# A change to a kernel

A Trainium2 kernel in Tile for eight cores. Each change is traced through the code before it is run; then its result is given, and at the end why.

## The inputs

From the reference program:

~~~python
kernel_name = 'mk_vit_tower_d1_tok_img768_r4_b78b77'
~~~

The reference program's inputs, by name, type and shape, before any split over the cores:

~~~text
x: bfloat16 [64, 12, 224, 224]
L0_tok_channel_weights: bfloat16 [12, 192]
L0_attn_Wqkv_w: bfloat16 [192, 576]
L0_attn_Wqkv_b: bfloat16 [576]
L0_attn_sel_w: bfloat16 [192, 2]
L0_attn_sel_b: bfloat16 [2]
L0_attn_out_w: bfloat16 [192, 192]
L0_attn_out_b: bfloat16 [192]
L0_attn_temperature: bfloat16 [1]
L0_ffn_in_weight: bfloat16 [768, 192]
L0_ffn_in_bias: bfloat16 [768]
L0_ffn_out_weight: bfloat16 [768, 192]
~~~

## The kernel

This version passes the check below. Parts that the changes do not touch are left out, as marked.

~~~python
import ml_dtypes
import numpy as np
import concourse.bass as bass
from concourse import mybir
from concourse.replica_groups import get_cc_xor_peer_info
BF = mybir.dt.bfloat16
F32 = mybir.dt.float32
U32 = mybir.dt.uint32
AF = mybir.ActivationFunctionType
OP = mybir.AluOpType
AX = mybir.AxisListType
PSUM = bass.MemoryType.PSUM
GROUPS = (2, 3, 3)
NB = 8
E = 192
HID = 768
NT = 196
NH = 12
TOP = 14
EPS = 1e-5
UNITS = [(g, m, 1) for g, n in enumerate(GROUPS) for m in range(n)]
NEG = -3.0e38
def input_shard_spec():
    return {"x": (("core_a", "core_b", "hbm"), None, None, None)}
class Consts:
    def __init__(self, np_dtype, rows):
        self.parts, self.at, self.width, self.np_dtype, self.rows = [], {}, 0, np_dtype, rows
    def add(self, name, a):
        a = np.asarray(a, np.float32)
        full = np.zeros((self.rows, a.shape[1]), np.float32)
        full[: a.shape[0]] = a
        self.at[name] = (self.width, a.shape)
        self.parts.append(full)
        self.width += a.shape[1]
    def load(self, nc, pool, dt, name, eng):
        arr = np.concatenate(self.parts, 1).astype(self.np_dtype)
        dram = nc.inline_tensor(arr)
        self.tile = pool.tile([self.rows, self.width], dt, name=name)
        eng.dma_start(out=self.tile[:], in_=dram[:, :])
    def __getitem__(self, name):
        o, (p, w) = self.at[name]
        return self.tile[:p, o:o + w]
def make_consts():
    bf = ml_dtypes.bfloat16
    cb = Consts(bf, 128)
    cb.add("S1", np.arange(112)[:, None] // 8 == np.arange(28)[None, :])
    ind = np.zeros((128, 14))
    for j in range(14):
        lo = j * 16 if j < 7 else 16 + (j - 7) * 16
        ind[lo:lo + 16, j] = 1
    cb.add("ind", ind)
    cb.add("mask7", np.arange(84)[:, None] // 12 == np.arange(7)[None, :])
    hm = np.arange(96)[:, None] // 16 == np.arange(6)[None, :]
    cb.add("hmq", 0.25 * hm)
    cb.add("hm12", np.concatenate([np.arange(96)[:, None] // 16 + 6 * a == np.arange(12)[None, :] for a in range(2)], 1))
    cb.add("ident", np.eye(128))
    cb.add("iota", 1 + np.tile(np.concatenate([np.arange(0, 196, 2), np.arange(1, 196, 2)])[None], (128, 1)))
    cs = Consts(bf, 13)
# ... lines 59 to 79 left out
    e[0, 12] = 1
    cs.add("e12", e)
    cs.add("ones", np.ones((8, 128)))
    cf = Consts(np.float32, 98)
    cf.add("identf", np.eye(98))
    cf.add("tok", 1 + 2 * np.arange(98)[:, None] + np.arange(2)[None, :])
    cf.add("bmask", np.eye(8))
    return cb, cs, cf
BIAS = 0.006
MODE = (0, 2, 1)
TICK = 3.4133
PHASE = 8.5
SEEN = 5000
WARM = 5.2
LAST = 30
GAP = 0.4
PATIENCE = 5
STAGE = {
    "pool": (10, 0, 174),
    "expand": (0, 161, 194),
    "features": (0, 127, 188),
    "masks": (281, 149, 177),
    "softmax": (165, 195, 196),
    "selected": (176, 202, 184),
    "unselected": (160, 182, 202),
    "dense": (201, 199, 280),
    "output": (218, 269, 367),
    "weights": (208, 88, 65),
}
def P(stage, g):
    return STAGE[stage][g]
class Stream:
    def __init__(self, gen, prio, t):
        self.gen, self.prio, self.ready = gen, prio, t
        self.want = next(gen)
class Interleave:
    LAT = 0.25
    SAME = 0.13
    def __init__(self, pools):
        self.engine, self.events, self.streams, self.table = {}, {}, [], None
        self.free = {k: [(0.0, i) for i in range(n)] for k, n in pools.items()}
        self.released, self.signalled, self.now = [], [], 0.0
        self.sent = []
        self.counted, self.filler, self.picked = {}, None, None
    def spawn(self, gen, prio):
        self.streams.append(Stream(gen, prio, self.now))
    def release(self, pool, idx):
        self.released.append((pool, idx))
    def signal(self, ev):
        self.signalled.append(ev)
    def start(self, s):
        eng, dur, o = s.want
        t = s.ready
        for ev in o.get("need", ()):
            if ev not in self.events:
                return None
            t = max(t, self.events[ev])
        t = max(t, o.get("at", 0.0))
        if "acq" in o:
            if not self.free[o["acq"]]:
                return None
            t = max(t, min(self.free[o["acq"]])[0])
        if isinstance(dur, dict):
            s.eng = min(dur, key=lambda e: max(t, self.engine.get(e, 0.0)) + dur[e])
            s.dur = dur[s.eng]
        else:
            s.eng, s.dur = eng, dur
        if s.eng:
# ... lines 148 to 155 left out
    def rate(self, t):
        k = int((t + PHASE) / TICK)
        if self.counted.get(k - 1, 0.0) < 3060:
            return 1200.0
        return 2400.0 if self.counted.get(k - 2, 0.0) < 3060 else 1950.0
    def passed(self, t, cols):
        k = int((t + PHASE) / TICK)
        self.counted[k] = self.counted.get(k, 0.0) + cols
    def keep_warm(self, until):
        t, n = self.engine.get("PE", 0.8), 0
        while until - t > GAP:
            if t > WARM and (self.counted.get(int((t + PHASE) / TICK), 0.0) > SEEN or t > LAST):
                t += 0.1
            else:
                n += 1
                self.passed(t, 256)
# ... lines 172 to 178 left out
    def run(self):
        while self.streams:
# ... lines 181 to 190 left out
            eng, dur, o = s.eng, s.dur, s.want[2]
            self.picked = eng
            if eng == "PE":
                t = self.keep_warm(t)
# ... lines 195 to 205 left out
            if eng:
                self.engine[eng] = end
            self.now = end + (self.LAT if eng else 0.0)
            try:
                s.want = s.gen.send(send)
                s.ready = end if s.want[2].get("chain") or not eng else end + (self.SAME if s.want[0] == eng else self.LAT)
            except StopIteration:
                self.streams.remove(s)
# ... lines 214 to 220 left out
def pe(n, cols, rows=128):
    t = Pass(n * max(0.0265, cols / 1600.0 + 0.0025))
    t.n, t.cols, t.rows = n, cols, rows
    return t
def dve(cols, n=1):
    return n * (0.07 + cols / 960.0)
def act(cols, n=1):
    return n * (0.055 + cols / 1200.0)
def pool_(cols, n=1):
    return n * (0.12 + cols / 600.0)
def kernel(tc, ins, outs):
# ... lines 232 to 236 left out
    V, A, G, T = nc.vector, nc.scalar, nc.gpsimd, nc.tensor
    pid = nc.sync.partition_id()
    cb, cs, cf = make_consts()
    NG = len(GROUPS)
    bases = [sum(GROUPS[:i]) for i in range(NG)]
    XB = 4
    with tc.sbuf_pool(name="x", bufs=1) as xp, tc.sbuf_pool(name="w", bufs=1) as wp, \
            tc.tile_pool(name="ps", bufs=1, space=PSUM) as pp:
        def bank(i, shape, dt=F32):
            return pp.tile(shape, dt, name=f"b{i}")
        spare = wp.tile([128, 640], BF, name="spare")
# ... lines 248 to 250 left out
        def load_x(m):
            xt[m] = xp.tile([112, 12, 448], BF, name=f"x{m % XB}")
            nc.sync.dma_start(out=xt[m][:], in_=xv[:, m * 12:(m + 1) * 12, :])
        load_x(0)
        cw = wp.tile([12, E], BF, name="cw")
# ... lines 256 to 259 left out
        selw = wp.tile([96, 2, 2], BF, name="selw")
        G.dma_start(out=selw[:], in_=selw_d.rearrange("(a p) t -> p a t", p=96))
        sc_b = wp.tile([128, 3], BF, name="sc_b")
        G.dma_start(out=sc_b[:, 0:2], in_=selb_d.rearrange("(o t) -> o t", o=1).broadcast_to([128, 2]))
        G.dma_start(out=sc_b[:, 2:3], in_=temp_d.rearrange("(o t) -> o t", o=1).broadcast_to([128, 1]))
        wqkv = wp.tile([96, 2, 608], BF, name="wqkv")
        G.memset(wqkv[:, :, 576:608], 0.0)
        w1 = wp.tile([128, 6, E], BF, name="w1")
        w2 = wp.tile([128, 6, E], BF, name="w2")
        wo = wp.tile([96, 2, E], BF, name="wo")
# ... lines 270 to 273 left out
        b1 = wp.tile([128, 6], BF, name="b1")
        G.dma_start(out=b1[:], in_=b1_d.rearrange("(p a) -> p a", p=128))
        bqkv = wp.tile([96, 6], BF, name="bqkv")
        G.dma_start(out=bqkv[:], in_=bqkv_d.rearrange("(a p) -> p a", p=96))
        bo = wp.tile([1, E], BF, name="bo")
        G.dma_start(out=bo[:], in_=bo_d.rearrange("(o t) -> o t", o=1))
        for m in range(1, XB):
            load_x(m)
        mhalf = wp.tile([128, 8], F32, name="mhalf")
        G.memset(mhalf[:], -0.5)
        gds, T2s, exs, prs = [], [], [], []
        for i in range(4):
            t = wp.tile([128, 6, 2, 226], BF, name=f"gd_{i}")
            G.memset(t[:, :, :, 196:226], 0.0)
            gds.append(t)
        for i in range(3):
            t = wp.tile([84, 424], BF, name=f"ex_{i}")
# ... lines 291 to 293 left out
        for i in range(2):
            t = wp.tile([128, 2, 4, 128], BF, name=f"h1_{i}")
            G.memset(t[:, :, :, 84:128], 0.0)
            h1s.append(t)
        for i, n in enumerate(GROUPS):
            t = wp.tile([84, n * 392 + 64], BF, name=f"E_{i}")
            G.memset(t[:, n * 392:], 0.0)
            Es.append(t)
            t = wp.tile([98, n, 2, 13], F32, name=f"pr_{i}")
            V.memset(t[:, :, :, 12:13], EPS)
            prs.append(t)
            t = wp.tile([128, n, 226], BF, name=f"T2_{i}")
            G.memset(t[:, :, 196:226], 0.0)
            T2s.append(t)
            t = wp.tile([98, n, 2, 128], BF, name=f"TT_{i}")
# ... lines 309 to 314 left out
            t = wp.tile([98, n, 2, 4, 32], BF, name=f"TC_{i}")
# ... lines 316 to 318 left out
            t = wp.tile([128, 3, n, TOP], BF, name=f"CT_{i}")
            V.memset(t[:], 0.0)
            CTs.append(t)
            t = wp.tile([97, 2, n * TOP], BF, name=f"lnT_{i}")
            V.memset(t[96:97, :, :], 1.0)
            lnTs.append(t)
            bds.append(wp.tile([n, n, TOP], BF, name=f"bd_{i}"))
            t = wp.tile([n * TOP, n, 226], BF, name=f"ST_{i}")
            G.memset(t[:, :, 196:226], 0.0)
            STs.append(t)
            t = wp.tile([n, 128], BF, name=f"iw_{i}")
            V.memset(t[:], -1.0)
            iws.append(t)
            for m0 in range(0, n, 2):
                nn = min(2, n - m0)
                t = wp.tile([128, nn * 168 + 44], BF, name=f"U_{i}_{m0}")
                V.memset(t[:], 0.0)
                Us[i, m0] = t
        rv = wp.tile([98, 8, NB, 2 * E], BF, name="rv")
        og = rv[:, 0].rearrange("p m (k e) -> p m k e", k=2)
        ov = out.rearrange("(r b) (p k) e -> p r b (k e)", r=8, k=2)
        il = Interleave({"b": 8, "h1": 2, "gd": 4, "ex": 3})
        def filler(i, n):
            t = bank(i, [128, 512])
            for _ in range(n):
                T.matmul(out=t[:, 0:256], lhsT=spare[:, 0:128], rhs=spare[:, 128:384], start=True, stop=True)
        il.filler = filler
        def either(a, v):
            return {"Act": act(a), "DVE": dve(v)}
        def evac(out, in_, scale=None):
            if il.picked == "Act":
                if scale is None:
                    A.copy(out=out, in_=in_)
                else:
                    A.activation(out=out, in_=in_, func=AF.Copy, scale=scale)
            elif scale is None:
                V.tensor_copy(out=out, in_=in_)
            else:
                V.tensor_scalar(out=out, in0=in_, scalar1=scale, scalar2=None, op0=OP.mult)
        W = {}
        def channel_weights():
            cwm = wp.tile([12, 2], F32, name="cwm")
# ... lines 361 to 363 left out
            cwcf = wp.tile([12, E], F32, name="cwcf")
            V.tensor_scalar(out=cwcf[:], in0=cw[:], scalar1=cwm[:, 1:2], scalar2=None, op0=OP.subtract)
            cwc = wp.tile([12, E], BF, name="cwc")
# ... lines 367 to 372 left out
            cTf = wp.tile([96, 2, 12], F32, name="cTf")
            V.tensor_copy(out=cTf[:], in_=pt[:])
            cT = wp.tile([96, 2, 2, 12], BF, name="cT")
            V.tensor_copy(out=cT[:, :, 0, :], in_=cTf[:])
            V.tensor_tensor(out=cT[:, :, 1, :], in0=cTf[:], in1=cT[:, :, 0, :], op=OP.subtract)
            dsel = wp.tile([96, 2], F32, name="dsel")
# ... lines 379 to 389 left out
            mq = wp.tile([12, 13], F32, name="mq")
            V.tensor_scalar(out=mq[:, 0:12], in0=pq[:, 0:12], scalar1=1.0 / E, scalar2=None, op0=OP.mult)
            V.tensor_copy(out=mq[:, 12:13], in_=pq[:, 12:13])
            w3s = wp.tile([12, 50], BF, name="w3s")
            V.memset(w3s[:, 25:37], 0.0)
            V.tensor_copy(out=w3s[:, 0:12], in_=cb["ident"][0:12, 0:12])
# ... lines 396 to 402 left out
            w3 = wp.tile([84, 50], BF, name="w3")
            V.tensor_copy(out=w3[:], in_=p3[:])
            sc = wp.tile([128, 3], F32, name="sc")
# ... lines 406 to 412 left out
        def setup():
            for (i, m0), t in Us.items():
                nn = min(2, GROUPS[i] - m0)
                yield "DVE", 0.25, dict(at=8.0)
                V.tensor_scalar(out=t[96:128, 0:nn * 168].rearrange("p (m h j) -> p m h j", m=nn, h=12), in0=cb["ident"][96:128, 96:96 + TOP].unsqueeze(1).unsqueeze(1).to_broadcast([32, nn, 12, TOP]),
                                scalar1=-100.0, scalar2=None, op0=OP.mult)
        def ffn_weights():
            cTp = wp.tile([97, 2, 128], BF, name="cTp")
            w1b = wp.tile([128, 6, 97], BF, name="w1b")
            w1t = wp.tile([97, 2, HID], BF, name="w1t")
            wf1 = wp.tile([128, HID], BF, name="wf1")
            wres = wp.tile([128, 193], BF, name="wres")
            wresn = wp.tile([83, E], BF, name="wresn")
# ... lines 426 to 464 left out
        def attention_weights():
            aq = wp.tile([96, 2, 13], F32, name="aq")
            ak = wp.tile([96, 2, 12], F32, name="ak")
            av = wp.tile([96, 2, 32], BF, name="av")
            akm = wp.tile([96, 2, 6, 12], F32, name="akm")
            avm = wp.tile([96, 2, 12, 32], BF, name="avm")
            gh = wp.tile([13, 2, 144], BF, name="gh")
            gflat = wp.tile([45, 12 * 45 + 83], BF, name="gbig")
            gbig = gflat[:, 0:540].rearrange("p (h c) -> p h c", h=12)
            fh = wp.tile([128, 3, E], BF, name="fh")
# ... lines 475 to 492 left out
            il.release("b", i)
            yield "Pool", 2.5, {}
            G.tensor_copy(out=aq[:, :, 12], in_=bqkv[:, 0:2])
            G.tensor_copy(out=av[:, :, 12], in_=bqkv[:, 4:6])
            for hc in range(2):
                G.tensor_tensor(out=akm[:, hc], in0=ak[:, hc, :].unsqueeze(1).to_broadcast([96, 6, 12]),
                                in1=cb["hmq"].unsqueeze(2).to_broadcast([96, 6, 12]), op=OP.mult)
            for hc in range(2):
                G.tensor_tensor(out=avm[:, hc], in0=av[:, hc, :].unsqueeze(1).to_broadcast([96, 12, 32]),
                                in1=cb["hm12"][:, hc * 12:hc * 12 + 12].unsqueeze(2).to_broadcast([96, 12, 32]), op=OP.mult)
            i = yield "PE", 0.5, dict(acq="b")
            pg = bank(i, [13, 144])
# ... lines 505 to 507 left out
            V.tensor_copy(out=gh[:, 0], in_=pg[:])
            V.tensor_tensor(out=gh[:, 1], in0=pg[:], in1=gh[:, 0], op=OP.subtract)
            il.release("b", i)
            i = yield "PE", 0.3, dict(acq="b")
# ... lines 512 to 518 left out
            il.release("b", i)
            il.signal("gbig")
            for t in range(3):
                i = yield "PE", 0.3, dict(acq="b")
# ... lines 523 to 529 left out
                il.release("b", i)
            il.signal("fh")
        def pool_image(g, m, s):
            gm = bases[g] + m
            i = yield "PE", pe(12, 28, 112), dict(acq="b", at=9.0 + 3.65 * gm if gm else 5.8, need=[("x", gm)] if gm >= XB else [])
            xm = xt[gm]
            p1 = bank(i, [128, 3, 14, 12])
            for c in range(12):
                if c and c % 3 == 0:
                    yield "PE", pe(12, 28, 112), dict(chain=True)
                for jh in range(2):
                    for r in range(2):
                        T.matmul(out=p1[:, jh:jh + 2].rearrange("p a i c -> p (a i) c")[:, :, c], lhsT=xm[:, c, r * 224 + jh * 96:r * 224 + jh * 96 + 128],
                                 rhs=cb["S1"], start=r == 0, stop=r == 1)
            if gm + XB < NB:
                load_x(gm + XB)
                il.signal(("x", gm + XB))
            h = yield "Act", act(336), dict(acq="h1")
            hh = h1s[h]
            p1v = p1[:, 0:2].rearrange("p a (b i) c -> p (a b) (i c)", b=2)
            A.copy(out=hh[:, 0, :, 0:84], in_=p1v)
            yield "DVE", dve(336), {}
            V.tensor_tensor(out=hh[:, 1, :, 0:84], in0=p1v, in1=hh[:, 0, :, 0:84], op=OP.subtract)
            il.release("b", i)
            if m == 0:
                s["p2i"] = yield "PE", pe(8, 7), dict(acq="b")
                s["p2"] = bank(s["p2i"], [128, s["n"], 2, 14])
                il.signal(("p2", g))
            else:
                yield "PE", pe(8, 7), dict(need=[("p2", g)])
            for ih in range(2):
                for jh in range(2):
                    for l in range(2):
                        T.matmul(out=s["p2"][:, m, ih, jh * 7:(jh + 1) * 7], lhsT=hh[:, l, jh * 2 + ih, :],
                                 rhs=cb["ind"][:, jh * 7:(jh + 1) * 7], start=l == 0, stop=l == 1)
            il.release("h1", h)
            il.signal(("pooled", g, m))
        def expand(g, s):
            n, Et = s["n"], Es[g]
            yield "DVE", dve(28 * n), dict(need=[("pooled", g, m) for m in range(n)])
            hi2 = wp.tile([84, n, 2, 14], BF, name=f"hi2_{g}")
            lo2 = wp.tile([84, n, 2, 14], BF, name=f"lo2_{g}")
            p2 = s["p2"]
            V.tensor_copy(out=hi2[:], in_=p2[:84])
            yield "DVE", dve(28 * n), {}
            V.tensor_tensor(out=lo2[:], in0=p2[:84], in1=hi2[:], op=OP.subtract)
            il.release("b", s["p2i"])
            Ev = Et[:, :n * 392].rearrange("p (m l i a j) -> p m l i a j", m=n, l=2, i=2, a=7)
            mk = cb["mask7"].unsqueeze(1).unsqueeze(3).to_broadcast([84, n, 7, 14])
            def half(eng, l, src, ih):
                eng.tensor_tensor(out=Ev[:, :, l, ih], in0=src[:, :, ih, :].unsqueeze(2).to_broadcast([84, n, 7, 14]), in1=mk, op=OP.mult)
            def low():
                for ih in range(2):
                    yield None, {"Pool": pool_(98 * n), "DVE": dve(98 * n)}, dict(chain=True)
                    half(G if il.picked == "Pool" else V, 1, lo2, ih)
                il.signal(("Elo", g))
            il.spawn(low(), P("expand", g))
            yield "DVE", dve(98 * n, 2), {}
            half(V, 0, hi2, 0)
            half(V, 0, hi2, 1)
            i = yield "PE", pe(6 * n, 25, 84), dict(acq="b", need=[("Elo", g), "w3"])
            p3 = bank(i, [128, n, 2, 25])
            w3 = W["w3"]
            for m in range(n):
                for k in range(2):
                    hi = Et[:, bass.ds(m * 392 + k, 128, step=2)]
                    lo = Et[:, bass.ds(m * 392 + 196 + k, 128, step=2)]
                    T.matmul(out=p3[:, m, k, :], lhsT=hi, rhs=w3[:, 0:25], start=True, stop=False)
                    T.matmul(out=p3[:, m, k, :], lhsT=hi, rhs=w3[:, 25:50], start=False, stop=False)
                    T.matmul(out=p3[:, m, k, :], lhsT=lo, rhs=w3[:, 0:25], start=False, stop=True)
            yield "DVE", dve(50 * n), {}
            pk = wp.tile([98, n, 2, 25], F32, name=f"pk_{g}")
            V.tensor_copy(out=pk[:], in_=p3[:98])
            il.release("b", i)
            yield "DVE", dve(24 * n), {}
            pr = prs[g]
            V.tensor_tensor(out=pr[:, :, :, 0:12], in0=pk[:, :, :, 0:12], in1=pk[:, :, :, 12:24], op=OP.mult)
            yield "DVE", dve(24 * n) + 0.03, {}
            sc = W["sc"]
            stt = wp.tile([98, 9, n, 2], F32, name=f"st_{g}")
            var, ve, rstd, s1, t1, t2, rr, r2, dd = [stt[:, i] for i in range(9)]
            V.tensor_reduce(out=ve, in_=pr[:], axis=AX.X, op=OP.add)
            V.tensor_scalar(out=t1, in0=pk[:, :, :, 24], scalar1=sc[:98, 0:1], scalar2=None, op0=OP.mult)
            yield "Pool", 0.1 + 0.41 * n, {}
            mh = mhalf[:98, :2 * n].rearrange("p (a b) -> p a b", b=2)
            G.tensor_tensor(out=rstd, in0=ve, in1=mh, op=OP.pow)
            ddT = wp.tile([98, 2, n], F32, name=f"ddT_{g}")
            s.update(pk=pk, var=var, rstd=rstd, s1=s1, t2=t2, rr=rr, r2=r2, dd=dd, ddT=ddT, mh=mh, ve=ve)
            il.spawn(features(g, s), P("features", g))
            yield "DVE", 0.08, {}
            V.tensor_tensor(out=ddT.rearrange("p k n -> p n k"), in0=t1, in1=rstd, op=OP.mult)
            il.signal(("dd", g))
            i = yield "PE", 0.35, dict(acq="b")
            pd = bank(i, [n, 98, 2])
            for k in range(2):
                T.transpose(out=pd[:, :, k], in_=ddT[:, k, :], identity=cf["identf"])
            yield "DVE", 0.27, {}
            pdf = pd.rearrange("m p k -> m (p k)")
            v16 = wp.tile([n, 16], F32, name=f"v16_{g}")
            i16 = wp.tile([n, 16], U32, name=f"i16_{g}")
            dw_ = wp.tile([n, 196], F32, name=f"dw_{g}")
# ... lines 631 to 642 left out
            yield "DVE", 0.13, {}
            V.tensor_tensor(out=bd[:], in0=iw[:, 96:96 + TOP].unsqueeze(1).to_broadcast([n, n, TOP]),
                            in1=cf["bmask"][:n, :n].unsqueeze(2).to_broadcast([n, n, TOP]), op=OP.mult)
            il.release("b", i)
            R = s["R"]
            i = yield "PE", 0.2, dict(acq="b")
            pi = bank(i, [128, R + 2 * n])
            T.matmul(out=pi[:, R + n:R + 2 * n], lhsT=iw[:], rhs=cb["ident"][:n, :n], start=True, stop=True)
            T.matmul(out=pi[:, 0:R], lhsT=cs["ones"][:n, :], rhs=bd[:], start=True, stop=True)
            T.matmul(out=pi[:R, R:R + n], lhsT=bd[:], rhs=cb["ident"][:n, :n], start=True, stop=True)
            yield "DVE", dve(TOP * n, 2) + 0.16, {}
            S = wp.tile([98, 2, n, TOP], BF, name=f"S_{g}")
            for k in range(2):
                V.tensor_scalar(out=S[:, k], in0=pi[:98, 0:R].rearrange("p (m s) -> p m s", m=n), scalar1=cf["tok"][:, k:k + 1], scalar2=None, op0=OP.is_equal)
            ic = wp.tile([128, 2 * n], F32, name=f"ic_{g}")
            V.tensor_copy(out=ic[96:128, n:2 * n], in_=pi[96:128, R + n:R + 2 * n])
            V.tensor_copy(out=ic[:R, 0:n], in_=pi[:R, R:R + n])
            il.release("b", i)
            s.update(S=S, ic=ic)
            il.signal(("S", g))
            il.spawn(masks(g, s), P("masks", g))
            TT = TTs[g]
            i = yield "PE", pe(2 * n, TOP, 98), dict(acq="b", need=[("TT", g)])
            pt = bank(i, [128, n, TOP])
            for m in range(n):
                for k in range(2):
                    T.matmul(out=pt[:, m, :], lhsT=TT[:, m, k, :], rhs=S[:, k, m, :], start=k == 0, stop=k == 1)
            il.signal(("gathered", g))
            yield "DVE", dve(TOP * n), {}
            Ts = wp.tile([83, n, TOP], BF, name=f"Ts_{g}")
            V.tensor_copy(out=Ts[:], in_=pt[:83])
            il.release("b", i)
            s["Ts"] = Ts
            il.signal(("Ts", g))
            for m0 in range(0, n, 2):
                il.spawn(attend(g, m0, min(2, n - m0), s), P("softmax", g))
            il.spawn(selected(g, s), P("selected", g))
            il.spawn(unselected(g, s), P("unselected", g))
            i = yield "PE", 0.2, dict(acq="b", need=["wf1"])
            phs = bank(i, [R, 193])
            T.matmul(out=phs[:], lhsT=Ts[:], rhs=W["wres"][0:83], start=True, stop=True)
            yield None, either(193, 193), {}
            hs = wp.tile([R, 193], F32, name=f"hs_{g}")
            evac(out=hs[:], in_=phs[:])
            il.release("b", i)
            s["hs"] = hs
            il.signal(("hs", g))
        def features(g, s):
            n, TT, TC = s["n"], TTs[g], TCs[g]
            pk, rstd, s1, t2, var, rr, r2, dd = [s[k] for k in ("pk", "rstd", "s1", "t2", "var", "rr", "r2", "dd")]
            P_ = pk[:, :, :, 0:12]
            pn = wp.tile([98, n, 2, 12], F32, name=f"pn_{g}")
            f = lambda a, b: TT[:, :, :, a:b]
            yield "DVE", 0.08, {}
            V.tensor_scalar(out=var, in0=s["ve"], scalar1=EPS, scalar2=None, op0=OP.subtract)
            yield "DVE", 0.16, {}
            V.scalar_tensor_tensor(out=t2, in0=rstd, scalar=1.0, in1=var, op0=OP.add, op1=OP.mult)
            V.tensor_scalar(out=s1, in0=rstd, scalar1=1.0, scalar2=None, op0=OP.add)
            yield "DVE", 0.08, {}
            V.tensor_tensor(out=t2, in0=t2, in1=s1, op=OP.mult)
            def norm():
                yield "DVE", dve(24 * n), {}
                V.tensor_tensor(out=pn[:], in0=P_, in1=rstd.unsqueeze(3).to_broadcast([98, n, 2, 12]), op=OP.mult)
                il.signal(("pn", g))
            il.spawn(norm(), P("features", g))
            def tanh():
                yield "Act", 0.1, dict(need=[("dd", g)])
                A.activation(out=dd, in_=s["ddT"].rearrange("p k n -> p n k"), func=AF.Tanh, scale=0.5, bias=W["sc"][:98, 1:2])
                il.signal(("tanh", g))
            il.spawn(tanh(), P("features", g))
            yield "Pool", 0.1 + 0.41 * n + 0.4 + pool_(24 * n, 2), {}
            G.tensor_scalar(out=t2, in0=t2, scalar1=EPS, scalar2=None, op0=OP.add)
            G.tensor_tensor(out=rr, in0=t2, in1=s["mh"], op=OP.pow)
            G.tensor_tensor(out=r2, in0=rr, in1=s1, op=OP.mult)
            G.tensor_copy(out=f(45, 57), in_=P_)
            G.tensor_tensor(out=f(57, 69), in0=P_, in1=f(45, 57), op=OP.subtract)
            yield "Pool", pool_(24 * n, 4), dict(need=[("pn", g)])
            G.tensor_copy(out=f(0, 12), in_=pn[:])
            G.tensor_copy(out=f(32, 44), in_=pn[:])
            G.tensor_tensor(out=f(12, 24), in0=pn[:], in1=f(0, 12), op=OP.subtract)
            G.tensor_tensor(out=f(69, 81), in0=P_, in1=r2.unsqueeze(3).to_broadcast([98, n, 2, 12]), op=OP.mult)
            yield "Pool", 0.15 + pool_(96 * n), dict(need=[("tanh", g)])
            G.tensor_scalar(out=f(82, 83), in0=dd.unsqueeze(3), scalar1=0.5, scalar2=0.5, op0=OP.mult, op1=OP.add)
            il.signal(("TT", g))
            il.spawn(keys(g, s), P("features", g))
            G.tensor_copy(out=TC.rearrange("p n k b c -> p (n k) b c")[:, :, :, 0:12],
                          in_=pn.rearrange("p n k c -> p (n k) c").unsqueeze(2).to_broadcast([98, 2 * n, 4, 12]))
        def keys(g, s):
            n, TT = s["n"], TTs[g]
            i = yield "PE", pe(2 * n, 98, 98), dict(acq="b", need=[("TT", g)])
            pT = bank(i, [128, n, 2, 98], BF)
            for m in range(n):
                for k in range(2):
                    T.transpose(out=pT[:, m, k, :], in_=TT[:, m, k, :], identity=cb["ident"][:98, :98])
            yield None, either(196 * n, 196 * n), {}
            T2 = T2s[g]
            evac(out=T2[:, :, 0:196], in_=pT.rearrange("p n k t -> p n (k t)"))
            il.release("b", i)
            s["T2"] = T2
            il.signal(("T2", g))
            for m0 in range(0, n, 2):
                il.spawn(dense(g, m0, min(2, n - m0), s), P("dense", g))
        def masks(g, s):
            n, R, ic = s["n"], s["R"], s["ic"]
            ST = STs[g]
            yield "DVE", 0.18 * n, dict(need=[("T2", g)])
            for m in range(n):
                V.tensor_scalar(out=s["T2"][96:128, m, 0:196], in0=cb["iota"][96:128], scalar1=ic[96:128, n + m:n + m + 1], scalar2=100.0, op0=OP.is_gt, op1=OP.mult)
            il.signal(("mb", g))
            yield "DVE", 0.18 * n, {}
            for m in range(n):
                V.tensor_scalar(out=ST[:, m, 0:196], in0=cb["iota"][:R], scalar1=ic[:R, m:m + 1], scalar2=None, op0=OP.is_equal)
            il.signal(("ST", g))
        def attend(g, m0, nn, s):
            Ts, CT, TC = s["Ts"], CTs[g], TCs[g]
            i = yield "PE", pe(12, TOP * nn, 45), dict(acq="b", need=["gbig"])
            pu = bank(i, [128, nn, 12, TOP])
            for h in range(NH):
                T.matmul(out=pu[:, :, h, :], lhsT=W["gbig"][:, h * 45:h * 45 + 128], rhs=Ts[0:45, m0:m0 + nn, :], start=True, stop=True)
            U = Us[g, m0]
            Uv = U[:, 0:nn * 168].rearrange("p (m h j) -> p m h j", m=nn, h=12)
            yield None, either(168 * nn, 168 * nn), {}
            evac(out=Uv[0:45], in_=pu[0:45])
            yield "DVE", dve(168 * nn), {}
            V.tensor_tensor(out=Uv[32:45], in0=pu[32:45], in1=Uv[32:45], op=OP.subtract)
            il.release("b", i)
            for a in range(nn):
                il.spawn(softmax(g, m0 + a, a, U, s), P("softmax", g))
            i = None
            for a in range(nn):
                if a == 0:
                    i = yield "PE", pe(2, 168, 98), dict(need=[("at", g, m0 + a)], acq="b")
                    pc = bank(i, [128, nn, 168])
                else:
                    yield "PE", pe(2, 168, 98), dict(need=[("at", g, m0 + a)])
                for k in range(2):
                    T.matmul(out=pc[:, a, :], lhsT=TC[:, m0 + a, k].rearrange("p b c -> p (b c)"), rhs=s["at", m0 + a][:, k, :], start=k == 0, stop=k == 1)
            pcv = pc.rearrange("p m (t b j) -> p b m t j", t=3, b=4)
            yield None, {"Act": act(42 * nn, 4), "DVE": dve(42 * nn, 4)}, {}
            for b in range(4):
                evac(out=CT[32 * b:32 * b + 13, :, m0:m0 + nn, :].rearrange("p t m j -> p m t j"), in_=pcv[32 * b:32 * b + 13, b])
            il.release("b", i)
            il.signal(("CT", g, m0))
        def softmax(g, m, a, U, s):
            R = s["R"]
            i = yield "PE", pe(2, 196), dict(acq="b", need=[("mb", g), ("T2", g)])
            ps = bank(i, [128, 2, 196])
            for q in range(2):
                T.matmul(out=ps[:, q, :], lhsT=U[:, a * 168 + q * 84:a * 168 + q * 84 + 128], rhs=s["T2"][:, m, 0:196], start=True, stop=True)
            yield "DVE", dve(392), {}
            nm = wp.tile([84, 2], F32, name=f"nm_{g}_{m}")
            V.tensor_reduce(out=nm[:], in_=ps[:84], axis=AX.X, op=OP.max, negate=True)
            e = yield "Act", act(196, 2) + 0.3, dict(tab="X", acq="ex")
            ex = exs[e]
            sm = wp.tile([84, 2], F32, name=f"sm_{g}_{m}")
            for q in range(2):
                A.activation(out=ex[:, q * 196:(q + 1) * 196], in_=ps[:84, q, :], func=AF.Exp, bias=nm[:, q:q + 1], accum_out=sm[:, q:q + 1])
            il.release("b", i)
            yield "DVE", 0.08, {}
            V.reciprocal(out=sm[:], in_=sm[:])
            yield "DVE", 0.25, {}
            dg = wp.tile([84, 2, 84], BF, name=f"dg_{g}_{m}")
            V.tensor_tensor(out=dg[:], in0=cb["ident"][:84, :84].unsqueeze(1).to_broadcast([84, 2, 84]),
                            in1=sm.unsqueeze(2).to_broadcast([84, 2, 84]), op=OP.mult)
            i = yield "PE", pe(4, 84, 84), dict(acq="b")
            pe_ = bank(i, [128, 2, 168])
            for q in range(2):
                for k in range(2):
                    T.matmul(out=pe_[:, k, q * 84:(q + 1) * 84], lhsT=ex[:, q * 196 + k * 98:q * 196 + k * 98 + 128], rhs=dg[:, q, :], start=True, stop=True)
            at = wp.tile([98, 2, 168], BF, name=f"at_{g}_{m}")
            yield None, either(336, 336), {}
            evac(out=at[:], in_=pe_[:98])
            il.release("b", i)
            il.release("ex", e)
            s["at", m] = at
            il.signal(("at", g, m))
        def selected(g, s):
            n, R = s["n"], s["R"]
            CT, lnT = CTs[g], lnTs[g]
            i = yield "PE", pe(3, 192), dict(acq="b", need=[("CT", g, m0) for m0 in range(0, n, 2)] + [("hs", g), "fh"])
            pz = bank(i, [R, E])
            for t in range(3):
                T.matmul(out=pz[:], lhsT=CT[:, t], rhs=W["fh"][:, t, :], start=t == 0, stop=t == 2)
            yield "DVE", 0.27, {}
            hs = s["hs"]
            h2 = wp.tile([R, E], F32, name=f"h2_{g}")
            V.scalar_tensor_tensor(out=h2[:], in0=pz[:], scalar=hs[:, 192:193], in1=hs[:, 0:E], op0=OP.mult, op1=OP.add)
            il.release("b", i)
            bs = wp.tile([R, 10], F32, name=f"bs_{g}")
            yield "DVE", 0.27, {}
            V.bn_stats(out=bs[:, 0:6], in_=h2[:])
            yield "DVE", 0.08, {}
            V.bn_aggr(out=bs[:, 6:8], in_=bs[:, 0:6])
            yield "Pool", 0.5, {}
            G.tensor_scalar(out=bs[:, 8:9], in0=bs[:, 7:8], scalar1=EPS, scalar2=None, op0=OP.add)
            G.tensor_tensor(out=bs[:, 9:10], in0=bs[:, 8:9], in1=mhalf[:R, 0:1], op=OP.pow)
            yield "DVE", dve(192), {}
            ln = wp.tile([R, E], BF, name=f"ln_{g}")
            V.tensor_scalar(out=ln[:], in0=h2[:], scalar1=bs[:, 6:7], scalar2=bs[:, 9:10], op0=OP.subtract, op1=OP.mult)
            i = yield "PE", pe(2, R), dict(acq="b")
            pl = bank(i, [96, 2, R], BF)
            for a in range(2):
                T.transpose(out=pl[:, a, :], in_=ln[:, a * 96:(a + 1) * 96], identity=cb["ident"][:R, :R])
            yield "DVE", dve(2 * R), {}
            V.tensor_copy(out=lnT[0:96], in_=pl[:])
            il.release("b", i)
            gs = wp.tile([128, 6, R], BF, name=f"gs_{g}")
            step = 6
            w1t = W["w1t"]
            for c0 in range(0, 6, step):
                i = yield "PE", pe(2 * step, R, 97), dict(acq="b", need=["wf1"])
                ph = bank(i, [128, step, R])
                for c in range(step):
                    d = c0 + c
                    T.matmul(out=ph[:, c, :], lhsT=w1t[0:96, 0, d * 128:(d + 1) * 128], rhs=lnT[0:96, 0, :], start=True, stop=False)
                    T.matmul(out=ph[:, c, :], lhsT=w1t[:, 1, d * 128:(d + 1) * 128], rhs=lnT[:, 1, :], start=False, stop=True)
                yield "Act", act(step * R), dict(tab="G")
                A.activation(out=gs[:, c0:c0 + step], in_=ph[:], func=AF.Gelu)
                il.release("b", i)
            yield "DVE", 0.1 + 6 * R / 1900.0, dict(need=[("gu", g)])
            V.tensor_tensor(out=gs[:], in0=gs[:], in1=s["gu"][:], op=OP.subtract)
            i = yield "PE", pe(7, 192), dict(acq="b", need=["w2n"])
            py = bank(i, [R, E])
            T.matmul(out=py[:], lhsT=s["Ts"][:], rhs=W["wresn"][:], start=True, stop=False)
            for c in range(6):
                T.matmul(out=py[:], lhsT=gs[:, c, :], rhs=w2[:, c, :], start=False, stop=c == 5)
            yield "DVE", dve(192), {}
            os_ = wp.tile([R, E], BF, name=f"os_{g}")
            V.tensor_tensor(out=os_[:], in0=py[:], in1=h2[:], op=OP.add)
            il.release("b", i)
            s["os"] = os_
            il.signal(("os", g))
        def unselected(g, s):
            R = s["R"]
            i = yield "PE", pe(6, R), dict(acq="b", need=["wf1"])
            ph = bank(i, [128, 6, R])
            for c in range(6):
                T.matmul(out=ph[:, c, :], lhsT=W["wf1"][0:83, c * 128:(c + 1) * 128], rhs=s["Ts"][:], start=True, stop=True)
            yield "Act", act(6 * R), dict(tab="G")
            gu = wp.tile([128, 6, R], BF, name=f"gu_{g}")
            A.activation(out=gu[:], in_=ph[:], func=AF.Gelu)
            il.release("b", i)
            s["gu"] = gu
            il.signal(("gu", g))
        def dense(g, m0, nn, s):
            T2, base = s["T2"], s["base"]
            e = yield None, 0.0, dict(acq="gd")
            gd = gds[e]
            def hidden(c):
                i = yield "PE", pe(1, 196 * nn), dict(acq="b", need=["wf1"])
                ph1 = bank(i, [128, nn, 196])
                T.matmul(out=ph1[:], lhsT=W["wf1"][:, c * 128:(c + 1) * 128], rhs=T2[:, m0:m0 + nn, 0:196], start=True, stop=True)
                yield "Act", act(196 * nn), dict(tab="G")
                A.activation(out=gd[:, c, 0:nn, 0:196], in_=ph1[:], func=AF.Gelu)
                il.release("b", i)
                il.signal(("gd", g, m0, c))
                if c + 2 < 6:
                    il.spawn(hidden(c + 2), P("dense", g))
            il.spawn(hidden(0), P("dense", g))
            il.spawn(hidden(1), P("dense", g))
            def output(a, e, gd, left):
                m = m0 + a
                mode = MODE[g]
                late = [("os", g)] if mode == 0 else []
                j = yield "PE", pe(8, 192), dict(acq="b", need=["wf1"] + [("gd", g, m0, c) for c in range(6)] + late)
                pz = bank(j, [128, 2, E])
                for k in range(2):
                    T.matmul(out=pz[:, k, :], lhsT=T2[:, m, k * 98:k * 98 + 128], rhs=W["wres"][:, 0:E], start=k == 0, stop=False)
                for c in range(6):
                    if c == 3:
# ... lines 913 to 916 left out
                left[0] -= 1
                if not left[0]:
                    il.release("gd", e)
                if mode == 2:
                    yield None, either(384, 384), {}
                    evac(out=og[:, base + m], in_=pz[:98])
                    il.release("b", j)
                    j = yield "PE", pe(2, 192, s["R"]), dict(need=[("os", g), ("ST", g)], acq="b")
                    pz = bank(j, [128, 2, E])
                else:
                    yield "PE", pe(2, 192, s["R"]), dict(need=[("os", g), ("ST", g)], chain=True)
                for k in range(2):
                    T.matmul(out=pz[:, k, :], lhsT=STs[g][:, m, k * 98:k * 98 + 128], rhs=s["os"][:], start=mode == 2 and k == 0, stop=k == 1)
                if mode == 2:
                    yield "DVE", dve(384), {}
                    V.tensor_tensor(out=og[:, base + m], in0=pz[:98], in1=og[:, base + m], op=OP.add)
                else:
                    yield None, either(384, 384), {}
                    evac(out=og[:, base + m], in_=pz[:98])
                il.release("b", j)
                il.signal(("og", g, m))
            left = [nn]
            for a in range(nn):
                il.spawn(output(a, e, gd, left), P("output", g) + a)
        def sender(cc, u, g, m0, n):
            yield "Pool", 0.4, dict(need=[("og", g, m0 + m) for m in range(n)])
            il.sent.append((il.now, n))
            send(nc, tc, cc, u, bases[g] + m0, n, rv, ov, pid)
        with tc.collective(replica_groups=[list(range(8))], shared_outs=[rv[:]], sems=len(UNITS)) as cc, tc.manual_schedule(engines=ENGINES):
            il.spawn(channel_weights(), 0)
            il.spawn(setup(), 30)
            il.spawn(ffn_weights(), P("weights", 2))
            il.spawn(attention_weights(), P("weights", 1))
            for g, n in enumerate(GROUPS):
                s = dict(n=n, base=bases[g], R=TOP * n)
                for m in range(n):
                    il.spawn(pool_image(g, m, s), P("pool", g) + m)
                il.spawn(expand(g, s), P("expand", g))
            for u, (g, m0, n) in enumerate(UNITS):
                il.spawn(sender(cc, u, g, m0, n), 0)
            il.run()
ENGINES = {mybir.EngineType.PE, mybir.EngineType.Activation, mybir.EngineType.DVE, mybir.EngineType.Pool, mybir.EngineType.SP}
def send(nc, tc, cc, i, base, n, rv, ov, pid):
    for arm in tc.SwitchCoreId([mybir.EngineType.Pool], n=256):
        rank = arm.logical % 8
        if rank == 0:
            if not base:
                cc.wait_entry_barrier(synchronizes=[rv[:, r] for r in range(1, 8)])
            total = 0
# ... lines 966 to 976 left out
~~~

## The check

Each version is built for the chip and then run in the instruction-level simulator with its race detector on. The run must end, and the outputs must be finite and agree with the reference within bounds. A version can fail by a data race, a semaphore race, a deadlock, NaN or inf, wrong values, a read of memory that it has not written, or a refusal by the build. The simulator fills memory that was never written with NaN and refuses most reads of bytes that still belong to an earlier tile. Tile gives a tile its slot at its first write; tiles of one tag take their slots in the order in which the code first writes them, while other ready work may be reordered; a deadlock over slots is found when the kernel is built.

## Change 1, to the kernel above

~~~diff
--- before.py
+++ after.py
@@ -597,19 +597,28 @@
                     T.matmul(out=p3[:, m, k, :], lhsT=hi, rhs=w3[:, 0:25], start=True, stop=False)
                     T.matmul(out=p3[:, m, k, :], lhsT=hi, rhs=w3[:, 25:50], start=False, stop=False)
                     T.matmul(out=p3[:, m, k, :], lhsT=lo, rhs=w3[:, 0:25], start=False, stop=True)
-            yield "DVE", dve(50 * n), {}
             pk = wp.tile([98, n, 2, 25], F32, name=f"pk_{g}")
-            V.tensor_copy(out=pk[:], in_=p3[:98])
-            il.release("b", i)
+            pr = prs[g]
+            users = [2]
+            def done():
+                users[0] -= 1
+                if not users[0]:
+                    il.release("b", i)
+            def unpack():
+                yield None, either(50 * n, 50 * n), {}
+                evac(out=pk[:], in_=p3[:98])
+                done()
+                il.signal(("pk", g))
+            il.spawn(unpack(), P("expand", g))
             yield "DVE", dve(24 * n), {}
-            pr = prs[g]
-            V.tensor_tensor(out=pr[:, :, :, 0:12], in0=pk[:, :, :, 0:12], in1=pk[:, :, :, 12:24], op=OP.mult)
+            V.tensor_tensor(out=pr[:, :, :, 0:12], in0=p3[:98, :, :, 0:12], in1=p3[:98, :, :, 12:24], op=OP.mult)
             yield "DVE", dve(24 * n) + 0.03, {}
             sc = W["sc"]
             stt = wp.tile([98, 9, n, 2], F32, name=f"st_{g}")
             var, ve, rstd, s1, t1, t2, rr, r2, dd = [stt[:, i] for i in range(9)]
             V.tensor_reduce(out=ve, in_=pr[:], axis=AX.X, op=OP.add)
-            V.tensor_scalar(out=t1, in0=pk[:, :, :, 24], scalar1=sc[:98, 0:1], scalar2=None, op0=OP.mult)
+            V.tensor_scalar(out=t1, in0=p3[:98, :, :, 24], scalar1=sc[:98, 0:1], scalar2=None, op0=OP.mult)
+            done()
             yield "Pool", 0.1 + 0.41 * n, {}
             mh = mhalf[:98, :2 * n].rearrange("p (a b) -> p a b", b=2)
             G.tensor_tensor(out=rstd, in0=ve, in1=mh, op=OP.pow)
@@ -701,7 +710,7 @@
             yield "DVE", 0.08, {}
             V.tensor_tensor(out=t2, in0=t2, in1=s1, op=OP.mult)
             def norm():
-                yield "DVE", dve(24 * n), {}
+                yield "DVE", dve(24 * n), dict(need=[("pk", g)])
                 V.tensor_tensor(out=pn[:], in0=P_, in1=rstd.unsqueeze(3).to_broadcast([98, n, 2, 12]), op=OP.mult)
                 il.signal(("pn", g))
             il.spawn(norm(), P("features", g))
@@ -710,7 +719,7 @@
                 A.activation(out=dd, in_=s["ddT"].rearrange("p k n -> p n k"), func=AF.Tanh, scale=0.5, bias=W["sc"][:98, 1:2])
                 il.signal(("tanh", g))
             il.spawn(tanh(), P("features", g))
-            yield "Pool", 0.1 + 0.41 * n + 0.4 + pool_(24 * n, 2), {}
+            yield "Pool", 0.1 + 0.41 * n + 0.4 + pool_(24 * n, 2), dict(need=[("pk", g)])
             G.tensor_scalar(out=t2, in0=t2, scalar1=EPS, scalar2=None, op0=OP.add)
             G.tensor_tensor(out=rr, in0=t2, in1=s["mh"], op=OP.pow)
             G.tensor_tensor(out=r2, in0=rr, in1=s1, op=OP.mult)
@@ -745,13 +754,13 @@
         def masks(g, s):
             n, R, ic = s["n"], s["R"], s["ic"]
             ST = STs[g]
-            yield "DVE", 0.18 * n, dict(need=[("T2", g)])
+            yield None, {"DVE": 0.18 * n, "Pool": pool_(196, n)}, dict(need=[("T2", g)])
             for m in range(n):
-                V.tensor_scalar(out=s["T2"][96:128, m, 0:196], in0=cb["iota"][96:128], scalar1=ic[96:128, n + m:n + m + 1], scalar2=100.0, op0=OP.is_gt, op1=OP.mult)
+                (G if il.picked == "Pool" else V).tensor_scalar(out=s["T2"][96:128, m, 0:196], in0=cb["iota"][96:128], scalar1=ic[96:128, n + m:n + m + 1], scalar2=100.0, op0=OP.is_gt, op1=OP.mult)
             il.signal(("mb", g))
-            yield "DVE", 0.18 * n, {}
+            yield None, {"DVE": 0.18 * n, "Pool": pool_(196, n)}, {}
             for m in range(n):
-                V.tensor_scalar(out=ST[:, m, 0:196], in0=cb["iota"][:R], scalar1=ic[:R, m:m + 1], scalar2=None, op0=OP.is_equal)
+                (G if il.picked == "Pool" else V).tensor_scalar(out=ST[:, m, 0:196], in0=cb["iota"][:R], scalar1=ic[:R, m:m + 1], scalar2=None, op0=OP.is_equal)
             il.signal(("ST", g))
         def attend(g, m0, nn, s):
             Ts, CT, TC = s["Ts"], CTs[g], TCs[g]
@@ -800,9 +809,9 @@
             il.release("b", i)
             yield "DVE", 0.08, {}
             V.reciprocal(out=sm[:], in_=sm[:])
-            yield "DVE", 0.25, {}
+            yield None, {"DVE": 0.25, "Pool": pool_(168)}, {}
             dg = wp.tile([84, 2, 84], BF, name=f"dg_{g}_{m}")
-            V.tensor_tensor(out=dg[:], in0=cb["ident"][:84, :84].unsqueeze(1).to_broadcast([84, 2, 84]),
+            (G if il.picked == "Pool" else V).tensor_tensor(out=dg[:], in0=cb["ident"][:84, :84].unsqueeze(1).to_broadcast([84, 2, 84]),
                             in1=sm.unsqueeze(2).to_broadcast([84, 2, 84]), op=OP.mult)
             i = yield "PE", pe(4, 84, 84), dict(acq="b")
             pe_ = bank(i, [128, 2, 168])
@@ -836,9 +845,9 @@
             yield "Pool", 0.5, {}
             G.tensor_scalar(out=bs[:, 8:9], in0=bs[:, 7:8], scalar1=EPS, scalar2=None, op0=OP.add)
             G.tensor_tensor(out=bs[:, 9:10], in0=bs[:, 8:9], in1=mhalf[:R, 0:1], op=OP.pow)
-            yield "DVE", dve(192), {}
+            yield None, {"DVE": dve(192), "Pool": pool_(192)}, {}
             ln = wp.tile([R, E], BF, name=f"ln_{g}")
-            V.tensor_scalar(out=ln[:], in0=h2[:], scalar1=bs[:, 6:7], scalar2=bs[:, 9:10], op0=OP.subtract, op1=OP.mult)
+            (G if il.picked == "Pool" else V).tensor_scalar(out=ln[:], in0=h2[:], scalar1=bs[:, 6:7], scalar2=bs[:, 9:10], op0=OP.subtract, op1=OP.mult)
             i = yield "PE", pe(2, R), dict(acq="b")
             pl = bank(i, [96, 2, R], BF)
             for a in range(2):
@@ -859,8 +868,8 @@
                 yield "Act", act(step * R), dict(tab="G")
                 A.activation(out=gs[:, c0:c0 + step], in_=ph[:], func=AF.Gelu)
                 il.release("b", i)
-            yield "DVE", 0.1 + 6 * R / 1900.0, dict(need=[("gu", g)])
-            V.tensor_tensor(out=gs[:], in0=gs[:], in1=s["gu"][:], op=OP.subtract)
+            yield None, {"DVE": 0.1 + 6 * R / 1900.0, "Pool": pool_(6 * R)}, dict(need=[("gu", g)])
+            (G if il.picked == "Pool" else V).tensor_tensor(out=gs[:], in0=gs[:], in1=s["gu"][:], op=OP.subtract)
             i = yield "PE", pe(7, 192), dict(acq="b", need=["w2n"])
             py = bank(i, [R, E])
             T.matmul(out=py[:], lhsT=s["Ts"][:], rhs=W["wresn"][:], start=True, stop=False)
~~~

### Trace

**Step 1. The hunks in order.**
- Hunk 1 (`expand`): the copy of `p3` into `pk` moves to a spawned `unpack`, on Act or DVE. `pr` and `t1` now come from `p3`, the PSUM bank. The bank is released by a two-user counter, `done`.
- Hunk 2 (`norm`): gains a need on `("pk", g)`.
- Hunk 3 (`features`): the first Pool yield gains the same need.
- Hunk 4 (`masks`): `T2` rows 96 to 127 and `ST` may be written by Pool.
- Hunk 5 (`softmax`): `dg` may be built on Pool.
- Hunk 6 (`selected`): `ln` may be computed on Pool.
- Hunk 7 (`selected`): the `gs - gu` difference may be computed on Pool.

No semaphore is named, no shape changes and no new tile is made.

**Step 2. Size and bytes of `p3`.** `p3 = bank(i, [128, n, 2, 25])` in fp32. For n = 2 that is 100 elements, 400 bytes; for n = 3 it is 150 elements, 600 bytes. Both fit one 2 KiB bank. Each slice `p3[:, m, k, :]` gets three matmuls, the first with `start=True`. For g = 0 the slices run (0,0), (0,1), (1,0), (1,1), and each is finished before the next starts. Columns 0 to 24 of all slices are therefore written before any of the three readers. In each group a reader covers only `[:98]`, and the matmuls write 128 rows. Nothing unwritten is read here.

**Step 3. The engines reading one bank.** `unpack` may run on Act while DVE computes `pr`. Can they collide in the bank? All the accesses go through one tile, and Tile serializes a same-bank pair of two engines within a tensor. That closes the collision; only time is lost.

**Step 4. Operands of the product.** The old line was `in0=pk[:, :, :, 0:12], in1=pk[:, :, :, 12:24]`, with `pk` a `wp` tile in SBUF. The new line is `V.tensor_tensor(out=pr[:, :, :, 0:12], in0=p3[:98, :, :, 0:12], in1=p3[:98, :, :, 12:24], op=OP.mult)`. `p3` comes from `bank`, which takes it from `pp`, created with `space=PSUM`. Both are full tensor inputs of shape [98, n, 2, 12], not `[P, 1]` scalars.

The Trainium skill's page "PSUM — Partial Sum Buffer" says that a VectorE instruction may have at most one tensor input in PSUM; given two, the chip reads the second as zeros without an error. The exceptions named there are pointer scalars and the match instruction pairs, and `tensor_tensor` is neither.

Is any path of the code free of this? `expand` runs once per group, for g = 0, 1 and 2. The yield before the product is `"DVE"` with no engine choice, so every schedule issues it, three times. The operand pair is illegal under the rule in all three.

**Step 5. What follows if it is not refused.** On the chip `in1` would be zeros, so `pr[:, :, :, 0:12]` is 0 and column 12 is `EPS` from the setup memset. `ve` would be 1e-5 for every token, and `rstd` its power -0.5, about 316. `var` in `features` becomes about 0. Normalized features, scores and the top selection would all change. The values stay finite, so the consequence is wrong values.

**Step 6. The other reads moved to `p3`.** `t1` takes `p3[:98, :, :, 24]` as its only tensor input, with `sc[:98, 0:1]` a pointer scalar in SBUF. One PSUM tensor input is legal. `evac` also has one PSUM input and an fp32 SBUF output, legal on Act and DVE.

**Step 7. The release counter.** `users = [2]`; one `done()` by `expand` after `t1`, one by `unpack` after the copy. The count goes 2, 1, 0, and the bank is released once. But `done` reads `i` from `expand`'s scope, and `expand` later executes `i = yield "PE", 0.35, dict(acq="b")`. The list comprehension `for i in range(9)` has its own scope and does not alter it.

Could `unpack` end after that reassignment? It would then release the bank of `pd` instead of that of `p3`. `unpack` has the same priority and is spawned before `expand`'s DVE yield, while `expand` still has three DVE stages and one Pool stage to pass before the new acquisition. It is probably picked first, but the picking lines of `run` are left out. The order of the two is not closed by a printed line, so this remains a possible slot fault only.

**Step 8. Reads of `pk`.** The readers left are `P_` in `norm` and in the Pool stage of `features`. `norm` needs `("pk", g)`; so does the first Pool yield, and the later Pool stages follow it in the same generator. `il.signal(("pk", g))` comes after the `evac`. Every reader is thus issued after the write, and Tile adds the semaphores.

**Step 9. Pool in `masks`.** Inputs are `cb["iota"]` and `ic`, output `T2` or `ST`, all `wp` tiles. `ic` is copied out of `pi` by DVE beforehand, so no Pool operand lies in PSUM. `ic` rows 96 to 127 of columns n to 2n-1 and rows 0 to R-1 of columns 0 to n-1 are written, which are the ranges read. The signals `mb` and `ST` still follow the writes.

**Step 10. Pool in `softmax` and `selected`.** `dg` reads `ident` and `sm`, both SBUF. `ln` reads `h2` and `bs`, both SBUF; `bs` columns 6 and 9 are written by `bn_aggr` and by the Pool power. `gs` and `gu` are SBUF bf16. No operand touches PSUM, so Pool's lack of a PSUM port does not matter. Elementwise in-place `gs` reads and writes the same addresses.

**Step 11. Weighing.** The deciding lines are printed. The certain fault is the pair of PSUM inputs in step 4, which lies on every schedule and is an operand combination that the hardware rule excludes. The release through a rebound `i` is only possible and comes later. The likeliest first report is a refusal when the product is built. If the builder lets it through, the fallback is wrong values as in step 5.

Verdict before the run: the build refuses it (chance of passing: 10 in 100).

### Result

The version was refused by the build.

~~~text
AssertionError: tensor_tensor: in0 and in1 cannot both be in PSUM; an instruction reads at most one non-scalar input from PSUM (copy one to SBUF first)
~~~

## Why change 1 failed

Another version passed the same check. Against the failing version (the hunks that bear on the fault; 7 others are left out):

~~~diff
--- before.py
+++ after.py
@@ -597,28 +597,19 @@
                     T.matmul(out=p3[:, m, k, :], lhsT=hi, rhs=w3[:, 0:25], start=True, stop=False)
                     T.matmul(out=p3[:, m, k, :], lhsT=hi, rhs=w3[:, 25:50], start=False, stop=False)
                     T.matmul(out=p3[:, m, k, :], lhsT=lo, rhs=w3[:, 0:25], start=False, stop=True)
+            yield "DVE", dve(50 * n), {}
             pk = wp.tile([98, n, 2, 25], F32, name=f"pk_{g}")
+            V.tensor_copy(out=pk[:], in_=p3[:98])
+            il.release("b", i)
+            yield "DVE", dve(24 * n), {}
             pr = prs[g]
-            users = [2]
-            def done():
-                users[0] -= 1
-                if not users[0]:
-                    il.release("b", i)
-            def unpack():
-                yield None, either(50 * n, 50 * n), {}
-                evac(out=pk[:], in_=p3[:98])
-                done()
-                il.signal(("pk", g))
-            il.spawn(unpack(), P("expand", g))
-            yield "DVE", dve(24 * n), {}
-            V.tensor_tensor(out=pr[:, :, :, 0:12], in0=p3[:98, :, :, 0:12], in1=p3[:98, :, :, 12:24], op=OP.mult)
+            V.tensor_tensor(out=pr[:, :, :, 0:12], in0=pk[:, :, :, 0:12], in1=pk[:, :, :, 12:24], op=OP.mult)
             yield "DVE", dve(24 * n) + 0.03, {}
             sc = W["sc"]
             stt = wp.tile([98, 9, n, 2], F32, name=f"st_{g}")
             var, ve, rstd, s1, t1, t2, rr, r2, dd = [stt[:, i] for i in range(9)]
             V.tensor_reduce(out=ve, in_=pr[:], axis=AX.X, op=OP.add)
-            V.tensor_scalar(out=t1, in0=p3[:98, :, :, 24], scalar1=sc[:98, 0:1], scalar2=None, op0=OP.mult)
-            done()
+            V.tensor_scalar(out=t1, in0=pk[:, :, :, 24], scalar1=sc[:98, 0:1], scalar2=None, op0=OP.mult)
             yield "Pool", 0.1 + 0.41 * n, {}
             mh = mhalf[:98, :2 * n].rearrange("p (a b) -> p a b", b=2)
             G.tensor_tensor(out=rstd, in0=ve, in1=mh, op=OP.pow)
~~~

`expand` now forms the product straight from the matmul's bank: `V.tensor_tensor(out=pr[:, :, :, 0:12], in0=p3[:98, :, :, 0:12], in1=p3[:98, :, :, 12:24], op=OP.mult)`. `p3` comes from `bank`, that is from `pp`, opened with `space=PSUM`, so both tensor inputs lie in PSUM, each [98, n, 2, 12]. Neither is a `[P, 1]` scalar.

The deciding rule is that an instruction reads at most one non-scalar input from PSUM. The message states it, and the Trainium skill's PSUM page states it for VectorE. The message prints no line, but it names the instruction and both operands, and no other `tensor_tensor` that the change alters has two PSUM inputs.

The yield before the product offers no engine but `"DVE"`, and `expand` is spawned for each of the three groups. No schedule avoids the pair, and the builder's assertion stops at it.

The repair's printed hunk puts back `V.tensor_copy(out=pk[:], in_=p3[:98])` and multiplies two slices of `pk`, a `wp` tile in SBUF. That cures the fault rather than silencing the check, and this copy is what protected the product in the passing kernel. Removing `users`, `done` and `unpack` follows from it; `t1`, with its single PSUM tensor input, was legal.

On a chip. The build refuses this version, so no program exists and nothing reaches a chip.

The trace in hindsight. The forecast was right, and for the right cause. Step 4 decided it: it took `p3` back to `space=PSUM`, counted two full tensor inputs, and showed that all three groups issue the product. Recounted, the bank holds 400 bytes for n = 2 and 600 for n = 3, and the release counter goes 2, 1, 0. 

Step 7 left the rebound `i` open, because the picking lines of `run` are left out. Three DVE stages and one Pool stage do stand before the new acquisition. The refusal settles nothing about that doubt (not run), and the passing version does not have `done`. The Pool choices of steps 9 and 10 are also unsettled: the build stopped before any run, and the hunks that would show whether the passing version keeps them are left out.

To carry over. When a change drops a PSUM-to-SBUF copy and points its readers at the bank, count the tensor inputs of each VectorE instruction that lie in PSUM: two slices of the same bank are still two.
